# Order of the VectorE prologue: the first one-hot tables against the weight spread, in a DLRM tower kernel with hand-written semaphores

A Trainium2 kernel in raw Bass, reviewed for correctness before it was run.

## The reference

~~~python
import numpy as np
import jax
import jax.numpy as jnp
def _softmax(x, axis=-1):
    return jax.nn.softmax(x, axis=axis)
def _gelu(x):
    return jax.nn.gelu(x, approximate=True)
def _silu(x):
    return jax.nn.silu(x)
def _sigmoid(x):
    return jax.nn.sigmoid(x)
def _layernorm(x, axis=-1, eps=1e-05):
    m = jnp.mean(x, axis=axis, keepdims=True)
    v = jnp.var(x, axis=axis, keepdims=True)
    return (x - m) / jnp.sqrt(v + eps)
def _scatter_add(tgt, idx, src, axis=0):
    return tgt.at[idx].add(src)
def _segment_sum(src, seg, n):
    return jax.ops.segment_sum(src, seg, n)
kernel_name = 'mk_dlrm_tower_d1_rec_r8_2d8ee4'
def setup_inputs(seed: int=0):
    np.random.seed(seed)
    _w = jnp.asarray
    def _rec_inputs():
        import jax
        import jax.numpy as jnp
        _tk = jax.random.key(seed)
        dense_ctx = jax.random.normal(jax.random.fold_in(_tk, 190), (2048, 16), jnp.float32)
        ids = jnp.stack([jax.random.randint(jax.random.fold_in(_tk, 200 + f), (2048,), 0, v, jnp.int32) for f, v in enumerate([12500, 1250, 1250, 125000, 1000, 1250, 12500, 1000, 12500, 125000, 1000, 12500, 1250, 1000, 125000, 1000])], axis=1)
        tbl_0 = 0.05 * jax.random.normal(jax.random.fold_in(_tk, 500 + 0), (12500, 16), jnp.float32)
        tbl_1 = 0.05 * jax.random.normal(jax.random.fold_in(_tk, 500 + 1), (1250, 16), jnp.float32)
        tbl_2 = 0.05 * jax.random.normal(jax.random.fold_in(_tk, 500 + 2), (1250, 16), jnp.float32)
        tbl_3 = 0.05 * jax.random.normal(jax.random.fold_in(_tk, 500 + 3), (125000, 16), jnp.float32)
        tbl_4 = 0.05 * jax.random.normal(jax.random.fold_in(_tk, 500 + 4), (1000, 16), jnp.float32)
        tbl_5 = 0.05 * jax.random.normal(jax.random.fold_in(_tk, 500 + 5), (1250, 16), jnp.float32)
        tbl_6 = 0.05 * jax.random.normal(jax.random.fold_in(_tk, 500 + 6), (12500, 16), jnp.float32)
        tbl_7 = 0.05 * jax.random.normal(jax.random.fold_in(_tk, 500 + 7), (1000, 16), jnp.float32)
        tbl_8 = 0.05 * jax.random.normal(jax.random.fold_in(_tk, 500 + 8), (12500, 16), jnp.float32)
        tbl_9 = 0.05 * jax.random.normal(jax.random.fold_in(_tk, 500 + 9), (125000, 16), jnp.float32)
        tbl_10 = 0.05 * jax.random.normal(jax.random.fold_in(_tk, 500 + 10), (1000, 16), jnp.float32)
        tbl_11 = 0.05 * jax.random.normal(jax.random.fold_in(_tk, 500 + 11), (12500, 16), jnp.float32)
        tbl_12 = 0.05 * jax.random.normal(jax.random.fold_in(_tk, 500 + 12), (1250, 16), jnp.float32)
        tbl_13 = 0.05 * jax.random.normal(jax.random.fold_in(_tk, 500 + 13), (1000, 16), jnp.float32)
        tbl_14 = 0.05 * jax.random.normal(jax.random.fold_in(_tk, 500 + 14), (125000, 16), jnp.float32)
        tbl_15 = 0.05 * jax.random.normal(jax.random.fold_in(_tk, 500 + 15), (1000, 16), jnp.float32)
        _rk = jax.random.fold_in(_tk, 7)
        r_x0 = -0.000233584 + 0.999828 * jax.random.normal(jax.random.fold_in(_rk, 101), (2048, 39, 16), jnp.float32)
        W_top1 = 0.0606339 * jax.random.normal(jax.random.fold_in(_tk, 801), (272, 512), jnp.float32)
        W_top2 = 0.0441942 * jax.random.normal(jax.random.fold_in(_tk, 802), (512, 256), jnp.float32)
        W_top3 = 0.0625 * jax.random.normal(jax.random.fold_in(_tk, 803), (256, 1), jnp.float32)
        b_top1 = jnp.zeros((512,), jnp.float32)
        b_top2 = jnp.zeros((256,), jnp.float32)
        return (dense_ctx, ids, tbl_0, tbl_1, tbl_2, tbl_3, tbl_4, tbl_5, tbl_6, tbl_7, tbl_8, tbl_9, tbl_10, tbl_11, tbl_12, tbl_13, tbl_14, tbl_15, r_x0, W_top1, b_top1, W_top2, b_top2, W_top3)
    dense_ctx, ids, tbl_0, tbl_1, tbl_2, tbl_3, tbl_4, tbl_5, tbl_6, tbl_7, tbl_8, tbl_9, tbl_10, tbl_11, tbl_12, tbl_13, tbl_14, tbl_15, r_x0, W_top1, b_top1, W_top2, b_top2, W_top3 = _rec_inputs()
    def _L0_rec_setup():
        import jax, jax.numpy as jnp
        import numpy as np
        B, S, F, D, K = (1024, 16, 39, 16, 16)
        key = jax.random.key(seed)
        k1, k2, k3, k4, k5 = jax.random.split(key, 5)
        xl = jax.random.normal(k1, (B, S, D), dtype=jnp.float32)
        x0 = jax.random.normal(k2, (B, F, D), dtype=jnp.float32)
        w = jnp.broadcast_to(jnp.eye(D, dtype=jnp.float32), (K, D, D)) + 0.02 * jax.random.normal(k3, (K, D, D), dtype=jnp.float32)
        alpha = jnp.ones((S * F, K), dtype=jnp.float32) + 0.02 * jax.random.normal(k4, (S * F, K), dtype=jnp.float32)
        hv = jnp.ones((K, D, 1), dtype=jnp.float32) + 0.02 * jax.random.normal(k5, (K, D, 1), dtype=jnp.float32)
        return {'xl': xl, 'x0': x0, 'w': w, 'alpha': alpha, 'hv': hv}
    _L0_rec_all = _L0_rec_setup()
    _L0_rec_in = {k: v for k, v in _L0_rec_all.items() if k in ('w', 'alpha', 'hv')}
    del _L0_rec_all
    return {'dense_ctx': dense_ctx, 'ids': ids, 'tbl_0': tbl_0, 'tbl_1': tbl_1, 'tbl_2': tbl_2, 'tbl_3': tbl_3, 'tbl_4': tbl_4, 'tbl_5': tbl_5, 'tbl_6': tbl_6, 'tbl_7': tbl_7, 'tbl_8': tbl_8, 'tbl_9': tbl_9, 'tbl_10': tbl_10, 'tbl_11': tbl_11, 'tbl_12': tbl_12, 'tbl_13': tbl_13, 'tbl_14': tbl_14, 'tbl_15': tbl_15, 'r_x0': r_x0, 'W_top1': W_top1, 'b_top1': b_top1, 'W_top2': W_top2, 'b_top2': b_top2, 'W_top3': W_top3, 'L0_rec_w': _L0_rec_in['w'], 'L0_rec_alpha': _L0_rec_in['alpha'], 'L0_rec_hv': _L0_rec_in['hv']}
def reference(dense_ctx, ids, tbl_0, tbl_1, tbl_2, tbl_3, tbl_4, tbl_5, tbl_6, tbl_7, tbl_8, tbl_9, tbl_10, tbl_11, tbl_12, tbl_13, tbl_14, tbl_15, r_x0, W_top1, b_top1, W_top2, b_top2, W_top3, L0_rec_w, L0_rec_alpha, L0_rec_hv):
    import jax
    import jax.numpy as jnp
    def _L0_rec_ref(xl, x0, w, alpha, hv):
        import jax, jax.numpy as jnp
        import numpy as np
        B, S, F, D, K = (1024, 16, 39, 16, 16)
        b, s, d = xl.shape
        f = x0.shape[1]
        A = jnp.repeat(x0, s, axis=1)
        Bm = jnp.repeat(xl, f, axis=2).reshape(b, s * f, d)
        out = jnp.einsum('bnh,bnd,nk,khd,kd->bkh', A, Bm, alpha, w, hv[..., 0])
        return out
    e = jnp.stack([tbl_0[ids[:, 0]], tbl_1[ids[:, 1]], tbl_2[ids[:, 2]], tbl_3[ids[:, 3]], tbl_4[ids[:, 4]], tbl_5[ids[:, 5]], tbl_6[ids[:, 6]], tbl_7[ids[:, 7]], tbl_8[ids[:, 8]], tbl_9[ids[:, 9]], tbl_10[ids[:, 10]], tbl_11[ids[:, 11]], tbl_12[ids[:, 12]], tbl_13[ids[:, 13]], tbl_14[ids[:, 14]], tbl_15[ids[:, 15]]], axis=1)
    z = _L0_rec_ref(e, r_x0, L0_rec_w, L0_rec_alpha, L0_rec_hv)
    z = z.reshape(z.shape[0], -1)
    h = jnp.concatenate([z, dense_ctx], axis=1)
    h = jnp.maximum(h @ W_top1 + b_top1, 0.0)
    h = jnp.maximum(h @ W_top2 + b_top2, 0.0)
    y = h @ W_top3
    return y
_drawn_inputs = setup_inputs
def setup_inputs(seed=0):
    import zlib
    import numpy as np
    out = dict(_drawn_inputs(seed))
    spreads = {'b_top1': (0.0, 0.1), 'b_top2': (0.0, 0.1)}
    factors = {}
    for name, (base, spread) in spreads.items():
        noise = np.random.default_rng([zlib.crc32(name.encode()), seed]).standard_normal(out[name].shape)
        drawn = base * np.exp(spread * noise) if base else spread * noise
        out[name] = jnp.asarray(drawn.astype(out[name].dtype))
    for name, factor in factors.items():
        out[name] = (out[name] * factor).astype(out[name].dtype)
    return out
~~~

## The kernel before

This version deadlocked:

~~~text
DeadlockException: Deadlock detected!
simulate(): machine quiescent with 6 timeline(s) still parked — deadlock:
  core 0 I-1262: parked on SemWait { wait: SyncWait { sync_type: semaphore, id: 147, ant_name: Some("rows_kept"), wait_mode: sem_ge_imm, wait_value: Some(2), wait_reg: None }, receive_overhead_ns: 4 }
  core 0 I-1893: parked on SemWait { wait: SyncWait { sync_type: semaphore, id: 132, ant_name: Some("v_spread"), wait_mode: sem_ge_imm, wait_value: Some(1), wait_reg: None }, receive_overhead_ns: 12 }
  core 0 I-320: parked on SemWait { wait: SyncWait { sync_type: semaphore, id: 148, ant_name: Some("e_spread"), wait_mode: sem_ge_imm, wait_value: Some(2), wait_reg: None }, receive_overhead_ns: 8 }
  core 0 I-75: parked on SemWait { wait: SyncWait { sync_type: semaphore, id: 139, ant_name: Some("m_summed"), wait_mode: sem_ge_imm, wait_value: Some(3), wait_reg: None }, receive_overhead_ns: 0 }
  core 0 I-794: parked on SemWait { wait: SyncWait { sync_type: semaphore, id: 146, ant_name: Some("hot_used"), wait_mode: sem_ge_imm, wait_value: Some(1), wait_reg: None }, receive_overhead_ns: 7 }
  core 0 I-796: parked on DeviceAcquire { device: Engine { engine: DVE, component: WAIT_STAGE }, role: OTHER, parts: DeviceParts { mask: 65535, mode: 0 } }
  Core 0: DVE waits for PE, PE waits for DVE.
  The program has branches, so an instruction said to be still to come may never run.
[cut]
~~~

~~~python
from contextlib import ExitStack
import concourse.bass as bass
from concourse import mybir
B, F, S, D, K = 2048, 39, 16, 16, 16
P = 128
BT = 4
CH = BT * P
NCH = B // CH
FT = (F + 7) // 8
HP = D // 2
QH = HP // 2
UNITS = 2 * FT
CW = 8
ZW = 2 * K
X_SLOTS = 5
VOCAB = [12500, 1250, 1250, 125000, 1000, 1250, 12500, 1000, 12500, 125000, 1000, 12500, 1250, 1000, 125000, 1000]
TP = 125
NEW = [[0, 1, 2, 3], [4, 5, 6], [7, 8, 9], [10, 11, 12, 13], [14, 15]]
HOT_FIRST = [[1, 2], [4, 5], [7], [10, 12, 13], [15]]
HOT_LATER = [[1], [4], [7], [10], [13]]
HOT = sum(HOT_LATER, []) + [f for f in sum(HOT_FIRST, []) if f not in sum(HOT_LATER, [])]
N_LATER = len(HOT_LATER)
N_HOT = len(HOT)
KT = {f: VOCAB[f] // TP for f in HOT}
KT_AT = {f: sum(KT[g] for g in HOT[:n]) for n, f in enumerate(HOT)}
KT_ALL = sum(KT.values())
H1, H2 = 512, 256
def _windows():
    found = []
    for ft in range(FT):
        fs = range(8 * ft, min(8 * ft + 8, F))
        found.append(next((base, inner) for base in range(S * D) for inner in range(4, 9)
                          if all(0 <= 256 * f // F - (base + 13 * (f % 8 // 2) + inner * (f % 2))
                                 and (256 * f + 255) // F - (base + 13 * (f % 8 // 2) + inner * (f % 2)) < CW
                                 for f in fs)))
    return found
WINDOWS = _windows()
def window_start(f):
    base, inner = WINDOWS[f // 8]
    return base + 13 * (f % 8 // 2) + inner * (f % 2)
EC = max(window_start(f) for f in range(8 * FT)) + CW
TABLES_0 = {-1: [(0, 0), (0, 1)], 0: [(0, 2)], 1: [(1, 0)], 2: [(0, 3)], 3: [(1, 1)], 4: [(0, 4)], 5: [(1, 2)],
            7: [(1, 3)], 9: [(1, 4)]}
WINS_0 = {-1: [(0, 0)], 0: [(0, 1)], 2: [(0, 2)], 4: [(0, 3)], 5: [(1, 0)], 6: [(0, 4)], 7: [(1, 1)], 9: [(1, 2)],
          10: [(1, 3)], 11: [(1, 4)]}
TABLES_N = {1: [(1, 0)], 3: [(1, 1)], 5: [(1, 2)], 7: [(1, 3)], 9: [(1, 4)]}
WINS_N = {5: [(1, 0)], 7: [(1, 1)], 9: [(1, 2)], 10: [(1, 3)], 11: [(1, 4)]}
def _sequence():
    tables, wins = [], []
    for slot in range(-1, UNITS + 2):
        for c, g in TABLES_0.get(slot, []):
            tables += [(c, f, slot) for f in (HOT_LATER if c else HOT_FIRST)[g]]
        wins += WINS_0.get(slot, [])
    return tables, wins
SEQ_TABLES, SEQ_WINS = _sequence()
def program(nc, t):
    fp32, bf16, fp16, i32 = mybir.dt.float32, mybir.dt.bfloat16, mybir.dt.float16, mybir.dt.int32
    ALU, ACT = mybir.AluOpType, mybir.ActivationFunctionType
    AX = mybir.AxisListType
    ctx = ExitStack()
    with ctx:
        def sb(name, shape, dt):
            return ctx.enter_context(nc.sbuf_tensor(name, shape, dt))
        def sem(name):
            return ctx.enter_context(nc.semaphore(name))
        banks = [ctx.enter_context(nc.psum_tensor(f"bank{n}", [P, 512], fp32)) for n in range(8)]
        z_bank, o_bank, v_bank, w_bank = banks[0:2], banks[2:4], banks[4], banks[5:8]
        ident = sb("ident", [P, P], fp32)
        h_mask = sb("h_mask", [P, 2 * P], fp32)
        k_mask = sb("k_mask", [P, K], fp32)
        row_no = sb("row_no", [P, KT_ALL], fp32)
        alpha = sb("alpha", [P, FT, K], fp32)
        alpha_r = sb("alpha_r", [P, 2, FT, K], fp32)
        alpha_p = sb("alpha_p", [P, 3, FT, K], bf16)
        w_dk = sb("w_dk", [P, 2, D], fp32)
        hv_dk = sb("hv_dk", [P, 2], fp32)
        v_dk = sb("v_dk", [P, 2, D], fp32)
        v_diag = sb("v_diag", [P, 2, 2 * P], fp32)
        m_w = sb("m_w", [P, FT, 2 * P], fp32)
        table = sb("table", [TP, KT_ALL, D], fp32)
        parts = sb("parts", [TP, KT_ALL, 3, D], bf16)
        ids_all = sb("ids_all", [P, B // P, S], i32)
        ids_now = sb("ids_now", [P, BT, S], i32)
        ids_flat = sb("ids_flat", [P, S * B // P], i32)
        ids_half = sb("ids_half", [P, S * B // P], fp16)
        ids_b = sb("ids_b", [TP, N_LATER, B], fp16)
        ids_b0 = sb("ids_b0", [TP, N_HOT - N_LATER, CH], fp16)
        onehot = sb("onehot", [TP, 2, max(KT.values()), CH], bf16)
        e = sb("e", [P, BT, EC], fp32)
        e_cols = sb("e_cols", [P, BT, FT * P], fp32)
        e_win = sb("e_win", [P, FT, CH], fp32)
        x0 = sb("x0", [P, X_SLOTS, QH * CH], fp32)
        prod = sb("prod", [P, 2, QH * CH], fp32)
        tower = sb("tower", [P, 8 * CH], fp32)
        h1 = tower[:, 0:4 * CH].rearrange("p (a c) -> p a c", a=H1 // P)
        h2 = tower[:, 4 * CH:6 * CH].rearrange("p (a c) -> p a c", a=H2 // P)
        z_t = tower[:, 6 * CH:8 * CH].rearrange("p (a c) -> p a c", a=2)
        n_win = FT * D * 64
        windows_c = tower[:, 0:n_win // 2].bitcast(bf16).rearrange("p (g d c) -> p g d c", g=FT, d=D)
        ab = tower[0:P // 2, n_win // 2:n_win // 2 + FT * 2 * P].rearrange("p (g c) -> p g c", g=FT)
        spare = x0[:, 3:5, :].rearrange("p a c -> p (a c)")
        rest = [spare[0:TP, n * KT_ALL * D:(n + 1) * KT_ALL * D].rearrange("p (k d) -> p k d", d=D) for n in range(2)]
        ab_t = spare[:, 2 * KT_ALL * D:2 * KT_ALL * D + FT * 2 * P].rearrange("p (g a c) -> p g a c", g=FT, a=2)
        ctx_t = sb("ctx_t", [D, B], fp32)
        w1_z = sb("w1_z", [P, 2, H1], fp32)
        w1_c = sb("w1_c", [D, H1], fp32)
        w2 = sb("w2", [P, H1 // P, H2], fp32)
        w3 = sb("w3", [P, H2 // P], fp32)
        b1 = sb("b1", [P, H1 // P], fp32)
        b2 = sb("b2", [P, H2 // P], fp32)
        y_row = sb("y_row", [1, CH], fp32)
        in_ids = sem("in_ids")
        in_ids_flat = sem("in_ids_flat")
        ids_stored = sem("ids_stored")
        in_ids_b = [sem(f"in_ids_b{n}") for n in range(N_HOT)]
        in_row_no = sem("in_row_no")
        in_small = sem("in_small")
        in_alpha = sem("in_alpha")
        in_win = sem("in_win")
        in_tables = sem("in_tables")
        in_tower = sem("in_tower")
        in_x0 = [sem(f"in_x0_{slot}") for slot in range(X_SLOTS)]
        gathered = [sem(f"gathered_{g}") for g in range(FT)]
        y_stored = sem("y_stored")
        ids_cast = sem("ids_cast")
        padded = sem("padded")
        v_made = sem("v_made")
        v_spread = sem("v_spread")
        alpha_split = sem("alpha_split")
        alpha_rest = sem("alpha_rest")
        ab_summed = sem("ab_summed")
        ab_kept = sem("ab_kept")
        ab_turned = sem("ab_turned")
        ab_t_kept = sem("ab_t_kept")
        m_summed = sem("m_summed")
        m_kept = sem("m_kept")
        split = sem("split")
        rest_made = sem("rest_made")
        ids_copied = sem("ids_copied")
        gathers_begun = sem("gathers_begun")
        hot_made = sem("hot_made")
        hot_used = sem("hot_used")
        rows_kept = sem("rows_kept")
        e_spread = sem("e_spread")
        win_turned = sem("win_turned")
        win_kept = sem("win_kept")
        prod_made = sem("prod_made")
        z_summed = sem("z_summed")
        z_kept = sem("z_kept")
        h1_summed = sem("h1_summed")
        h1_made = sem("h1_made")
        h2_summed = sem("h2_summed")
        h2_made = sem("h2_made")
        y_summed = sem("y_summed")
        y_kept = sem("y_kept")
        N_SMALL_LOADS, N_TOWER_LOADS = 5, 7
        def place_table(i, first, c, f):
            if first:
                return [s[:2] for s in SEQ_TABLES].index((c, f))
            return i * N_LATER + (len(SEQ_TABLES) - N_LATER + sum(HOT_LATER, []).index(f))
        def place_window(i, first, c, ft):
            if first:
                return SEQ_WINS.index((c, ft))
            return i * FT + (len(SEQ_WINS) - FT + ft)
        def hot_tables(i, first, slot):
            return [(c, f) for c, g in (TABLES_0 if first else TABLES_N).get(slot, [])
                    for f in (HOT_FIRST if c == 0 else HOT_LATER)[g]]
        def windows_of(first, slot):
            return (WINS_0 if first else WINS_N).get(slot, [])
        def spreads_that_read(i, first, ft):
            return place_window(i, first, 0, min(ft + 1, FT - 1)) + 1 if first else \
                (i - 1) * FT + (len(SEQ_WINS) - FT + min(ft + 1, FT - 1)) + 1
        def place_slot(first, c, f):
            return place_table(0, True, c, f) % 2 if first else sum(HOT_LATER, []).index(f) % 2
        def hot_free(i, first, c, f):
            if first:
                return place_table(0, True, c, f) - 1
            n = sum(HOT_LATER, []).index(f)
            return i * N_LATER + (len(SEQ_TABLES) - N_LATER + max(n - 1, 0))
        def group_of(f):
            return next(g for g in range(FT) if f in NEW[g])
        block = ctx.enter_context(nc.Block())
        @block.sync
        def _(sp):
            def load_x0(unit, slot):
                sp.dma_start(x0[:, slot, :], t["x0"][bass.ds(unit * 2 * CW, 2 * CW), :].unsqueeze(1).to_broadcast(
                    [2 * CW, CW, QH * CH])).then_inc(in_x0[slot], 16)
            sp.dma_start(ids_flat[:], t["ids_t"].rearrange("f (a b) -> (f a) b", b=S * B // P)).then_inc(in_ids_flat, 16)
            sp.dma_start(ids_all[:], t["ids"].rearrange("(t p) f -> p t f", p=P)).then_inc(in_ids, 16)
            sp.dma_start(alpha[:], t["alpha"].rearrange("(g p) k -> p g k", p=P)).then_inc(in_alpha, 16)
            sp.dma_start(windows_c, t["windows_c"]).then_inc(in_win, 16)
            sp.wait_ge(ids_stored, 16)
            for f in sum(HOT_FIRST, []):
                n = HOT.index(f)
                row = t["ids_half"][f:f + 1, :]
                if n < N_LATER:
                    sp.dma_start(ids_b[:, n, :], row.to_broadcast([TP, B])).then_inc(in_ids_b[n], 16)
                else:
                    sp.dma_start(ids_b0[:, n - N_LATER, :], row[:, 0:CH].to_broadcast([TP, CH])).then_inc(in_ids_b[n], 16)
            for unit in range(3):
                load_x0(unit, unit)
            sp.dma_start(w1_z[:], t["w1_z"].rearrange("(a p) n -> p a n", p=P)).then_inc(in_tower, 16)
            sp.dma_start(w1_c[:], t["w1_c"]).then_inc(in_tower, 16)
            sp.dma_start(ctx_t[:], t["ctx_t"]).then_inc(in_tower, 16)
            sp.dma_start(b1[:], t["b1"]).then_inc(in_tower, 16)
            sp.wait_ge(split, 3)
            sp.wait_ge(m_summed, (FT + 1) // 2)
            for unit in range(3, X_SLOTS):
                load_x0(unit, unit)
            sp.dma_start(w2[:], t["w2"].rearrange("(a p) n -> p a n", p=P)).then_inc(in_tower, 16)
            sp.dma_start(b2[:], t["b2"]).then_inc(in_tower, 16)
            sp.dma_start(w3[:], t["w3"]).then_inc(in_tower, 16)
            def reload_x0(i, u):
                sp.wait_ge(prod_made, i * UNITS + u + 1)
                load_x0(i * UNITS + u + X_SLOTS, u % X_SLOTS)
            with sp.Fori(0, NCH - 1) as i:
                for u in range(UNITS):
                    reload_x0(i, u)
            for u in range(UNITS - X_SLOTS):
                reload_x0(NCH - 1, u)
        @block.gpsimd
        def _(pool):
            def gathers(g, hot):
                for f in NEW[g]:
                    if f not in hot:
                        for bt in range(BT):
                            nc.gpsimd.indirect_dma_start(
                                out=e[:, bt, f * D:(f + 1) * D], out_offset=None, in_=t[f"tbl_{f}"][:, :],
                                in_offset=bass.IndirectOffsetOnAxis(ap=ids_now[:, bt, f:f + 1], axis=0)
                            ).then_inc(gathered[g], 16)
            def per_chunk(g):
                return 16 * BT * (len(NEW[g]) - len(HOT_LATER[g]))
            def in_first(g):
                return 16 * BT * (len(NEW[g]) - len(HOT_FIRST[g]))
            pool.wait_ge(in_ids, 16)
            nc.gpsimd.tensor_copy(ids_now[:], ids_all[:, 0:BT, :]).then_inc(ids_copied, 1)
            pool.wait_ge(ids_copied, 1)
            for g in range(FT):
                gathers(g, HOT_FIRST[g])
            def chunk_gathers(c, second):
                for g in range(FT):
                    fields = slice(NEW[g][0], NEW[g][-1] + 1)
                    pool.wait_ge(gathered[g], (c - 1) * per_chunk(g) + in_first(g))
                    pool.sem_inc(gathers_begun, 1)
                    nc.gpsimd.tensor_copy(ids_now[:, :, fields], ids_all[:, bass.ds(c * BT, BT), fields]).then_inc(ids_copied, 1)
                    pool.wait_ge(e_spread, spreads_that_read(c - 1, second, g))
                    pool.sem_inc(gathers_begun, 1)
                    pool.wait_ge(ids_copied, (c - 1) * FT + g + 2)
                    pool.sem_inc(gathers_begun, 1)
                    gathers(g, HOT_LATER[g])
            chunk_gathers(1, True)
            with pool.Fori(2, NCH) as c:
                chunk_gathers(c, False)
        @block.vector
        def _(dve):
            def make_hot(i, first, c, f):
                at = place_table(i, first, c, f)
                slot = place_slot(first, c, f)
                if not first or at >= 2:
                    dve.wait_ge(hot_used, hot_free(i, first, c, f))
                n = HOT.index(f)
                if first and c == 0:
                    dve.wait_ge(in_ids_b[n], 16)
                    ids = ids_b[:, n, 0:CH] if n < N_LATER else ids_b0[:, n - N_LATER, :]
                else:
                    ids = ids_b[:, n, bass.ds((i + 1) * CH, CH)]
                for k in range(KT[f]):
                    last = nc.vector.tensor_scalar(onehot[:, slot, k, :], ids, row_no[0:TP, KT_AT[f] + k:KT_AT[f] + k + 1],
                                                   None, ALU.is_equal)
                last.then_inc(hot_made, 1)
            def keep_rows(i, first, c, f):
                dve.wait_ge(hot_used, place_table(i, first, c, f) + 1)
                if not (first and c == 0):
                    dve.wait_ge(e_spread, spreads_that_read(i, first, group_of(f)))
                parts_ps = o_bank[place_slot(first, c, f)][:, 0:BT * 3 * D].rearrange("p (b s d) -> p b d s", b=BT, s=3)
                nc.vector.tensor_reduce(e[:, :, f * D:(f + 1) * D], parts_ps, AX.X, ALU.add).then_inc(rows_kept, 1)
            dve.wait_ge(in_ids_flat, 16)
            nc.vector.tensor_scalar(ids_half[:], ids_flat[:], 2048.0, None, ALU.min).then_inc(ids_cast, 1)
            nc.vector.memset(e[:, :, S * D:], 0.0).then_inc(padded, 1)
            for n in range(2):
                dve.wait_ge(alpha_split, n + 1)
                nc.vector.tensor_tensor(alpha_r[:, n, :, :], alpha[:] if n == 0 else alpha_r[:, 0, :, :],
                                        alpha_p[:, n, :, :], ALU.subtract).then_inc(alpha_rest, 1)
                if n == 0:
                    dve.wait_ge(alpha_rest, 1)
            for n in range(2):
                dve.wait_ge(split, n + 1)
                if n == 1:
                    dve.wait_ge(rest_made, 1)
                nc.vector.tensor_tensor(rest[n], table[:] if n == 0 else rest[0], parts[:, :, n, :],
                                        ALU.subtract).then_inc(rest_made, 1)
            dve.wait_ge(in_row_no, 16)
            pending = []
            def keep_pending(i, first, keep_if):
                for item in [x for x in pending if keep_if(x)]:
                    pending.remove(item)
                    keep_rows(i, first, item[1], item[2])
            def make_tables(i, first, slot):
                for c, f in hot_tables(i, first, slot):
                    if first:
                        place = place_table(0, True, c, f)
                        keep_pending(i, first, lambda x: x[0] <= place - 2)
                    else:
                        place = sum(HOT_LATER, []).index(f)
                    make_hot(i, first, c, f)
                    pending.append((place, c, f, slot))
            make_tables(0, True, -1)
            dve.wait_ge(in_small, 16 * N_SMALL_LOADS)
            for a in range(2):
                last = nc.vector.tensor_scalar(v_dk[:, a, :], w_dk[:, a, :], hv_dk[:, a:a + 1], None, ALU.mult)
            last.then_inc(v_made, 1)
            dve.wait_ge(v_made, 1)
            for a in range(2):
                last = nc.vector.tensor_tensor(
                    v_diag[:, a, :].rearrange("p (g k h) -> p g k h", g=HP, k=K),
                    v_dk[:, a, :].rearrange("p (g h) -> p g h", g=HP).unsqueeze(2).to_broadcast([P, HP, K, 2]),
                    k_mask[:].unsqueeze(1).unsqueeze(3).to_broadcast([P, HP, K, 2]), ALU.mult)
            last.then_inc(v_spread, 1)
            for ft in range(0, FT, 2):
                n = min(2, FT - ft)
                dve.wait_ge(m_summed, ft // 2 + 1)
                src = w_bank[ft // 2][:, 0:n * 2 * P].rearrange("p (a c) -> p a c", a=n)
                nc.vector.tensor_tensor(m_w[:, ft:ft + n, :], src, h_mask[:].unsqueeze(1).to_broadcast([P, n, 2 * P]),
                                        ALU.mult).then_inc(m_kept, 1)
            keep_pending(0, True, lambda x: True)
            def chunk_units(i, first, more):
                for u in range(UNITS):
                    ft = u // 2
                    dve.wait_ge(in_x0[u % X_SLOTS], i * 32 + 16 * (u // X_SLOTS + 1))
                    if u % 2 == 0:
                        dve.wait_ge(win_kept, place_window(i, True, 0, ft) + 1 if first
                                    else (i - 1) * FT + (len(SEQ_WINS) - FT + ft) + 1)
                    if not first or u >= 2:
                        dve.wait_ge(z_summed, i * UNITS + u - 1)
                    nc.vector.tensor_tensor(
                        prod[:, u % 2, :].rearrange("p (q b) -> p q b", q=QH),
                        x0[:, u % X_SLOTS, :].rearrange("p (q b) -> p q b", q=QH),
                        e_win[:, ft, :].unsqueeze(1).to_broadcast([P, QH, CH]), ALU.mult).then_inc(prod_made, 1)
                    if more:
                        make_tables(i, first, u)
                        keep_pending(i, first, lambda x: x[3] < u)
                if more:
                    keep_pending(i, first, lambda x: True)
            chunk_units(0, True, True)
            with dve.Fori(1, NCH - 1) as i:
                chunk_units(i, False, True)
            chunk_units(NCH - 1, False, False)
        @block.scalar
        def _(act):
            act.dma_start(row_no[:], t["row_no"]).then_inc(in_row_no, 16)
            for f in HOT:
                act.dma_start(table[:, KT_AT[f]:KT_AT[f] + KT[f], :],
                              t[f"tbl_{f}"].rearrange("(p k) d -> p k d", p=TP)).then_inc(in_tables, 16)
            act.wait_ge(ids_cast, 1)
            act.dma_start(t["ids_half"].rearrange("f (a b) -> (f a) b", b=S * B // P), ids_half[:]).then_inc(ids_stored, 16)
            act.dma_start(ident[:], t["ident"]).then_inc(in_small, 16)
            act.dma_start(k_mask[:], t["k_mask"]).then_inc(in_small, 16)
            act.dma_start(h_mask[:], t["h_mask"]).then_inc(in_small, 16)
            act.dma_start(w_dk[:], t["w_dk"].rearrange("(a p) h -> p a h", p=P)).then_inc(in_small, 16)
            act.dma_start(hv_dk[:], t["hv_dk"]).then_inc(in_small, 16)
            act.wait_ge(in_alpha, 16)
            nc.scalar.copy(alpha_p[:, 0, :, :], alpha[:]).then_inc(alpha_split, 1)
            for n in range(2):
                act.wait_ge(alpha_rest, n + 1)
                nc.scalar.copy(alpha_p[:, n + 1, :, :], alpha_r[:, n, :, :]).then_inc(alpha_split, 1)
            act.wait_ge(in_tables, 16 * N_HOT)
            nc.scalar.copy(parts[:, :, 0, :], table[:]).then_inc(split, 1)
            for n in range(2):
                act.wait_ge(rest_made, n + 1)
                nc.scalar.copy(parts[:, :, n + 1, :], rest[n]).then_inc(split, 1)
            for ft in range(0, FT, 2):
                n = min(2, FT - ft)
                act.wait_ge(ab_summed, ft // 2 + 1)
                nc.scalar.copy(ab[:, ft:ft + n, :].rearrange("p a c -> p (a c)"),
                               w_bank[ft // 2][0:P // 2, 0:n * 2 * P]).then_inc(ab_kept, 1)
            for ft in range(0, FT, 2):
                n = min(2, FT - ft)
                act.wait_ge(ab_turned, ft // 2 + 1)
                src = (o_bank + [v_bank])[ft // 2][:, 0:n * P].rearrange("p (m c) -> p m c", c=CW)
                nc.scalar.copy(ab_t[:, ft:ft + n, :, :].rearrange("p a s (f h c) -> p (a s f) h c", h=2, c=CW),
                               src.unsqueeze(2).to_broadcast([P, n * 2 * 8, 2, CW])).then_inc(ab_t_kept, 1)
            def spread_e(i, first, c, ft):
                hot = (HOT_FIRST if first and c == 0 else HOT_LATER)[ft]
                act.wait_ge(rows_kept, place_table(i, first, c, hot[-1]) + 1)
                begun = BT * (len(NEW[ft]) - len(HOT_FIRST[ft]))
                if not (first and c == 0):
                    begun = (i + 1) * (BT * (len(NEW[ft]) - len(HOT_LATER[ft]))) + begun
                act.wait_ge(gathered[ft], begun * 16)
                if first and c == 0:
                    act.wait_ge(padded, 1)
                else:
                    act.wait_ge(win_turned, place_window(0, True, 0, ft) + 1 if first
                                else (i - 1) * FT + (len(SEQ_WINS) - FT + ft) + 1)
                base, inner = WINDOWS[ft]
                for lo in range(2):
                    for bt in range(BT):
                        src = bass.AP(e, bt * EC + base + inner * lo, [[BT * EC, P], [13, 4], [0, 2], [1, CW]])
                        dst = bass.AP(e_cols, bt * FT * P + ft * P + 2 * CW * lo,
                                      [[BT * FT * P, P], [4 * CW, 4], [CW, 2], [1, CW]])
                        last = nc.scalar.copy(dst, src)
                last.then_inc(e_spread, 1)
            def keep_windows(i, first, c, ft):
                act.wait_ge(win_turned, place_window(i, first, c, ft) + 1)
                if not (first and c == 0):
                    act.wait_ge(prod_made, i * UNITS + 2 * ft + 2)
                nc.scalar.copy(e_win[:, ft, :], v_bank[:]).then_inc(win_kept, 1)
            spread_e(0, True, 0, 0)
            keep_windows(0, True, 0, 0)
            act.wait_ge(in_tower, 16 * N_TOWER_LOADS)
            def chunk_rest(i, first, more):
                def windows(slot, spread_only=False, keep_only=False):
                    for c, ft in (windows_of(first, slot) if more or slot < 0 else []):
                        if not keep_only:
                            spread_e(i, first, c, ft)
                        if not spread_only:
                            keep_windows(i, first, c, ft)
                def keep_z(half):
                    act.wait_ge(z_summed, i * UNITS + UNITS - 1 + half)
                    nc.scalar.copy(z_t[:, half, :], z_bank[half][:]).then_inc(z_kept, 1)
                for u in range(UNITS - 1):
                    windows(u)
                windows(UNITS - 1, spread_only=True)
                keep_z(0)
                keep_z(1)
                windows(UNITS - 1, keep_only=True)
                windows(UNITS)
                for m in range(H1 // P):
                    act.wait_ge(h1_summed, i * (H1 // P) + m + 1)
                    nc.scalar.activation(h1[:, m, :], w_bank[m % 3][:], ACT.Relu, bias=b1[:, m:m + 1]).then_inc(h1_made, 1)
                windows(UNITS + 1, spread_only=True)
                for n in range(H2 // P):
                    act.wait_ge(h2_summed, i * (H2 // P) + n + 1)
                    nc.scalar.activation(h2[:, n, :], w_bank[n + 1][:], ACT.Relu, bias=b2[:, n:n + 1]).then_inc(h2_made, 1)
                windows(UNITS + 1, keep_only=True)
                act.wait_ge(y_summed, i + 1)
                if not first:
                    act.wait_ge(y_stored, i * 16)
                nc.scalar.copy(y_row[:], w_bank[0][0:1, :]).then_inc(y_kept, 1)
                act.wait_ge(y_kept, i + 1)
                act.dma_start(t["out"][bass.ds(i, 1), :], y_row[:]).then_inc(y_stored, 16)
            chunk_rest(0, True, True)
            with act.Fori(1, NCH - 1) as i:
                chunk_rest(i, False, True)
            chunk_rest(NCH - 1, False, False)
            act.wait_ge(y_stored, 16 * NCH)
        @block.tensor
        def _(pe):
            def table_rows(i, first, slot):
                for c, f in hot_tables(i, first, slot):
                    at = place_table(i, first, c, f)
                    pe.wait_ge(hot_made, at + 1)
                    if not first or at >= 2:
                        pe.wait_ge(rows_kept, hot_free(i, first, c, f))
                    half = place_slot(first, c, f)
                    for bt in range(BT):
                        for k in range(KT[f]):
                            last = nc.tensor.matmul(o_bank[half][:, bt * 3 * D:(bt + 1) * 3 * D],
                                                    onehot[:, half, k, bt * P:(bt + 1) * P],
                                                    parts[:, KT_AT[f] + k, :, :].rearrange("p s d -> p (s d)"),
                                                    start=k == 0, stop=k == KT[f] - 1)
                    last.then_inc(hot_used, 1)
            def turn_windows(i, first, slot):
                for c, ft in windows_of(first, slot):
                    at = place_window(i, first, c, ft)
                    pe.wait_ge(e_spread, at + 1)
                    if not first or at >= 1:
                        pe.wait_ge(win_kept, at)
                    for bt in range(BT):
                        last = nc.tensor.transpose(v_bank[:, bt * P:(bt + 1) * P], e_cols[:, bt, ft * P:(ft + 1) * P], ident[:])
                    last.then_inc(win_turned, 1)
            pe.wait_ge(alpha_split, 3)
            pe.wait_ge(in_win, 16)
            for ft in range(FT):
                for d in range(D):
                    at = (ft % 2) * 2 * P + d * K
                    for n in range(3):
                        last = nc.tensor.matmul(w_bank[ft // 2][0:P // 2, at:at + K], windows_c[:, ft, d, :],
                                                alpha_p[:, n, ft, :], start=n == 0, stop=n == 2)
                if ft % 2 or ft == FT - 1:
                    last.then_inc(ab_summed, 1)
            pe.wait_ge(in_small, 16 * N_SMALL_LOADS)
            for ft in range(FT):
                if ft % 2 == 0:
                    pe.wait_ge(ab_kept, ft // 2 + 1)
                for a in range(2):
                    at = (ft % 2 * 2 + a) * (P // 2)
                    last = nc.tensor.transpose((o_bank + [v_bank])[ft // 2][:, at:at + P // 2],
                                               ab[:, ft, a * P:(a + 1) * P], ident[0:P // 2, 0:P // 2])
                if ft % 2 or ft == FT - 1:
                    last.then_inc(ab_turned, 1)
            pe.wait_ge(v_spread, 1)
            for ft in range(FT):
                if ft % 2 == 0:
                    pe.wait_ge(ab_t_kept, ft // 2 + 1)
                at = ft % 2 * 2 * P
                for a in range(2):
                    last = nc.tensor.matmul(w_bank[ft // 2][:, at:at + 2 * P], ab_t[:, ft, a, :], v_diag[:, a, :],
                                            start=a == 0, stop=a == 1)
                if ft % 2 or ft == FT - 1:
                    last.then_inc(m_summed, 1)
            pe.wait_ge(split, 3)
            table_rows(0, True, -1)
            turn_windows(0, True, -1)
            pe.wait_ge(m_kept, (FT + 1) // 2)
            def contract(i, u):
                ft, half = divmod(u, 2)
                pe.wait_ge(prod_made, i * UNITS + u + 1)
                for q in range(QH):
                    at = (QH * half + q) * ZW
                    last = nc.tensor.matmul(z_bank[half][q * ZW:(q + 1) * ZW, :], m_w[:, ft, at:at + ZW],
                                            prod[:, u % 2, q * CH:(q + 1) * CH], start=ft == 0, stop=ft == FT - 1)
                last.then_inc(z_summed, 1)
            def tower_all(i, first, more):
                def layer1(m, steps):
                    for step in steps:
                        if step == 0 and m == 0 and not first:
                            pe.wait_ge(y_kept, i)
                        if step == 0 and m == 3:
                            pe.wait_ge(h1_made, i * (H1 // P) + 1)
                        if step < 2:
                            w, x = w1_z[:, step, m * P:(m + 1) * P], z_t[:, step, :]
                        else:
                            w, x = w1_c[:, m * P:(m + 1) * P], ctx_t[:, bass.ds(i * CH, CH)]
                        last = nc.tensor.matmul(w_bank[m % 3][:], w, x, start=step == 0, stop=step == 1)
                    return last
                if first:
                    pe.wait_ge(in_tower, 16 * N_TOWER_LOADS)
                pe.wait_ge(z_kept, i * 2 + 1)
                for m in range(2):
                    layer1(m, (0, 2))
                if more:
                    turn_windows(i, first, UNITS)
                pe.wait_ge(z_kept, i * 2 + 2)
                for m in range(2):
                    layer1(m, (1,)).then_inc(h1_summed, 1)
                for m in range(2, H1 // P):
                    layer1(m, (0, 2, 1)).then_inc(h1_summed, 1)
                for n in range(H2 // P):
                    for m in range(H1 // P):
                        if n == 0 and m in (0, 3):
                            pe.wait_ge(h1_made, i * (H1 // P) + max(m, 2) + 1)
                        last = nc.tensor.matmul(w_bank[n + 1][:], w2[:, m, n * P:(n + 1) * P], h1[:, m, :],
                                                start=m == 0, stop=m == H1 // P - 1)
                    last.then_inc(h2_summed, 1)
                if more:
                    turn_windows(i, first, UNITS + 1)
                for n in range(H2 // P):
                    pe.wait_ge(h2_made, i * (H2 // P) + n + 1)
                    last = nc.tensor.matmul(w_bank[0][0:1, :], w3[:, n:n + 1], h2[:, n, :], start=n == 0, stop=n == 1)
                last.then_inc(y_summed, 1)
            def chunk_all(i, first, more):
                for u in range(UNITS):
                    contract(i, u)
                    if more:
                        if first:
                            turn_windows(i, first, u)
                        table_rows(i, first, u)
                        if not first:
                            turn_windows(i, first, u)
                tower_all(i, first, more)
            chunk_all(0, True, True)
            with pe.Fori(1, NCH - 1) as i:
                chunk_all(i, False, True)
            chunk_all(NCH - 1, False, False)
def _constants():
    import ml_dtypes
    import numpy as np
    part = np.arange(P)
    windows_c = np.zeros((P, FT, D, 8, CW), ml_dtypes.bfloat16)
    for f in range(F):
        for g in range(256):
            j, d = divmod(g, D)
            windows_c[(f % 8) * 16 + j, f // 8, d, f % 8, (256 * f + g) // F - window_start(f)] = 1.0
    h_mask = ((part[:, None] // CW) % 2 == np.arange(2 * P)[None, :] % 2).astype(np.float32)
    k_mask = (part[:, None] % K == np.arange(K)[None, :]).astype(np.float32)
    row_no = np.concatenate([part[:, None] * KT[f] + np.arange(KT[f])[None, :] for f in HOT], axis=1).astype(np.float32)
    return {"windows_c": windows_c.reshape(P, FT, D, 64), "h_mask": h_mask, "k_mask": k_mask,
            "row_no": row_no, "ident": np.eye(P, dtype=np.float32)}
def kernel(**inputs):
    import numpy as np
    import concourse.bacc as bacc
    from concourse.bass_utils import run_bass_kernel_spmd
    a = {name: np.asarray(value) for name, value in inputs.items()}
    w1 = a["W_top1"]
    x0 = np.concatenate([a["r_x0"], np.zeros((B, 8 * FT - F, D), np.float32)], axis=1)
    x0 = x0.reshape(NCH, CH, FT, 8, 2, QH, 2).transpose(0, 2, 4, 3, 6, 5, 1)
    arrays = _constants()
    arrays.update({f"tbl_{f}": a[f"tbl_{f}"] for f in range(S)})
    arrays.update({
        "ids": a["ids"], "ids_t": a["ids"].T, "x0": x0.reshape(NCH * UNITS * 2 * CW, QH * CH), "ctx_t": a["dense_ctx"].T,
        "alpha": np.concatenate([a["L0_rec_alpha"], np.zeros((P * FT - S * F, K), np.float32)]),
        "w_dk": a["L0_rec_w"].transpose(2, 0, 1).reshape(D * K, D),
        "hv_dk": a["L0_rec_hv"].transpose(1, 0, 2).reshape(2, P).T,
        "w1_z": w1[0:K * D].reshape(K, HP, 2, H1).transpose(1, 0, 2, 3).reshape(K * D, H1), "w1_c": w1[K * D:],
        "b1": a["b_top1"].reshape(H1 // P, P).T, "w2": a["W_top2"], "b2": a["b_top2"].reshape(H2 // P, P).T,
        "w3": a["W_top3"].reshape(H2 // P, P).T,
    })
    arrays = {f"{name}_dram": np.ascontiguousarray(value) for name, value in arrays.items()}
    nc = bacc.Bacc("TRN2", target_bir_lowering=False, num_devices=1)
    t = {name.removesuffix("_dram"): nc.dram_tensor(name, value.shape, mybir.dt.from_np(value.dtype), kind="ExternalInput").ap()
         for name, value in arrays.items()}
    t["ids_half"] = nc.dram_tensor("ids_half_dram", (S, B), mybir.dt.float16).ap()
    out = nc.dram_tensor("out_dram", (B, 1), mybir.dt.float32, kind="ExternalOutput").ap()
    t["out"] = out.rearrange("(c b) o -> c (b o)", c=NCH)
    program(nc, t)
    return run_bass_kernel_spmd(nc, [arrays], core_ids=[0]).results[0]["out_dram"]
~~~

## The change

The kernel builds small-vocabulary embedding rows on TensorE from one-hot matrices and fetches the other rows with indirect DMAs, then contracts them with `x0` and runs the three-layer tower, four chunks of 512 rows. Two one-hot buffers and two PSUM banks alternate between tables, so VectorE must collect an early table before it builds the third. The edit moves `make_tables(0, True, -1)` behind the `v_dk`/`v_diag` work. TensorE then gets `v_spread`, finishes the `m_w` products and reaches its first `table_rows` while VectorE builds the tables.

~~~diff
--- before.py
+++ after.py
@@ -303,9 +303,8 @@
                     else:
                         place = sum(HOT_LATER, []).index(f)
                     make_hot(i, first, c, f)
                     pending.append((place, c, f, slot))
-            make_tables(0, True, -1)
             dve.wait_ge(in_small, 16 * N_SMALL_LOADS)
             for a in range(2):
                 last = nc.vector.tensor_scalar(v_dk[:, a, :], w_dk[:, a, :], hv_dk[:, a:a + 1], None, ALU.mult)
             last.then_inc(v_made, 1)
@@ -315,8 +314,9 @@
                     v_diag[:, a, :].rearrange("p (g k h) -> p g k h", g=HP, k=K),
                     v_dk[:, a, :].rearrange("p (g h) -> p g h", g=HP).unsqueeze(2).to_broadcast([P, HP, K, 2]),
                     k_mask[:].unsqueeze(1).unsqueeze(3).to_broadcast([P, HP, K, 2]), ALU.mult)
             last.then_inc(v_spread, 1)
+            make_tables(0, True, -1)
             for ft in range(0, FT, 2):
                 n = min(2, FT - ft)
                 dve.wait_ge(m_summed, ft // 2 + 1)
                 src = w_bank[ft // 2][:, 0:n * 2 * P].rearrange("p (a c) -> p a c", a=n)
~~~

## The check

The check is the build for the chip, then a run in the instruction-level simulator with its race detector on. The run must end, and the outputs must be finite and agree with the reference within bounds. The ways it can end:

A. it passes
B. a data race: two accesses to the same memory (SBUF, PSUM or DRAM) that nothing orders, a PSUM bank conflict among them
C. a semaphore race: a wait that different increments can meet, or an increment or clear that is not ordered with a wait and can change what the wait sees
D. deadlock or hang: instructions wait on each other for ever, whether the build finds the cycle, the simulator stops, or the run times out
E. NaN or inf turns up in an output or on the way
F. wrong values: finite, but they differ from the reference by more than the check allows
G. a read of memory that was never written or still holds another tile's data, or an access out of bounds
H. the build refuses the kernel: no space, an operand or instruction that the hardware rules do not allow, or a check of the builder such as low-precision accumulation
I. the chip stops the program with an error

## The review, before the run

**The old cycle.** Slot -1 holds four tables (fields 1, 2, 4, 5, places 0–3). Place 2 triggers `keep_rows` of place 0, which waits `hot_used` >= 1. TensorE reaches `table_rows` only after `pe.wait_ge(v_spread, 1)`. With `v_spread` now raised first, TensorE completes `m_summed` = 3 without VectorE, then does places 0 and 1. VectorE keeps 0, builds 2, keeps 1, builds 3. TensorE's waits `rows_kept` >= 1 and >= 2 are met. `m_kept` and the last two keeps follow. The cycle is gone.

**Rest of chunk 0.** The 14 table places and 10 window places were walked slot by slot. Every `hot_used`, `rows_kept`, `e_spread`, `win_kept` and `z_summed` wait has its producer earlier. The loop trips use places 14+ and 10+, and `hot_free` handles the 18→19 reuse of slot 0. No further deadlock was found.

**Safe.**
- `x0` slots 3–4 (`rest`, `ab_t`) are reloaded only after `split` 3 and `m_summed` 3. Each slot has its own semaphore, with 32 per chunk.
- `tower` is reused after TensorE has read `windows_c` and `ab`.
- `o_bank`, `v_bank` and `w_bank` are handed over by semaphore at each change of engine.
- The `z_bank` groups sit in separate quadrants, so `start` does not clear a neighbour. `start` in `table_rows` only follows finished groups.
- fp16 ids clipped at 2048 are exact for vocabularies up to 1250. The three bf16 parts are accurate enough.
- `e_cols` is fully written, and the padding of `e` is zeroed.

**Least trust: `HOT_LATER` against `NEW`.** `HOT_LATER = [[1], [4], [7], [10], [13]]`, but `NEW[3] = [10, 11, 12, 13]` and `NEW[4] = [14, 15]`. Field 13 is listed under group 4 and belongs to group 3. `gathers(g, hot)` gathers every `f not in hot` of its own group, so it skips only fields in that group's own list.

1. From chunk 1 on, group 3 gathers 11, 12 **and 13**. VectorE also writes field 13 at place 13 (slot 9) through `keep_rows(0, True, 1, 13)`. Both target `e[:, :, 208:224]`.
   - Each side waits `e_spread` >= 6 (`spreads_that_read` of group 3), which orders both after chunk 0's readers but not against each other.
   - VectorE never waits on `gathered[3]`. Up to then ScalarE has waited only for its first 64, so `hot_used` >= 14 carries no such order either. This is an unordered write against a write.

2. ScalarE's `spread_e(0, True, 1, 3)` reads columns up to 210, which are in field 13. It waits `rows_kept` >= 13 (field 10, place 12), not 14. VectorE's write of field 13 is therefore unordered with this read.

3. Group 4 gathers two fields, 8 DMAs or 128 per chunk. `per_chunk(4)` gives 16·4·(2−1) = 64. After chunk 1 the total is 64 + 128 = 192, while ScalarE waits for 128.
   - Eight of twelve gathers can satisfy the wait, so fields 14 and 15 may be read while still landing.
   - The pool's chunk 2 wait of 128 is short too, so `ids_now` can be overwritten under a live gather.
   - The Trainium skill's DMA page says of a shared semaphore that later transfers' partial completions can fill an earlier wait's count.

The order of discovery favours item 1. `spread_e` for window (1,4) itself waits `rows_kept` >= 14, so VectorE's conflicting write of field 13 precedes the short `gathered[4]` wait. Both writers of field 13 carry nearly the same values, so a plain run might hide item 1. The race detector would not.

The edit cures the deadlock it aimed at and lets the run reach chunk 1's tables, where field 13 has two unordered writers.

Chances: A 0.08, B 0.71, C 0.11, D 0.05, E 0.01, F 0.02, G 0.01, H 0.01, I 0.00.

Forecast: B.

## The result

The version failed with a data race.

~~~text
RaceCondition: Single-core race (core 0)
WRITE(e) without proper synchronization with prior op WRITE(e) that updates gathered_3 to 208, but this WRITE only waited on gathered_3 >= 64. The prior op is SDMA packets on SWDGE queue 0 (qPoolDynamic) engines 0,1,2,3,4,5,6,7,8,9,10,11,12,13,14,15 (#64 on engine 0).
Prior Instruction I-454 :  PL DMACopy out=[dt.float32@e_set+208:[[1052, 128], [1, 16]]] in=[dt.float32@tbl_13_dram_set:[[16, 1000], [1, 16]], dt.int32@ids_now_set+13:[[64, 128], [1, 1]], R[Pool_last_index_452]] queue=qPoolDynamic mode=Copy oob_is_err=True cce_op=AluOpType.bypass single_packet=False ant_dge_precooked=False  update:S[gathered_3]+=16
Current Instruction I-991 : DVE TensorReduce wait:S[e_spread]>=6 out=[dt.float32@e_set+208:[[1052, 128], [263, 4], [1, 16]]] in=[dt.float32@bank3_set:[[512, 128], [48, 4], [1, 16], [16, 3]]] op=AluOpType.add axis=AxisListType.X  update:S[rows_kept]++1
~~~

## The repair

A later version passed the same check. Against the failing version:

~~~diff
--- before.py
+++ after.py
@@ -17,7 +17,7 @@
 TP = 125
 NEW = [[0, 1, 2, 3], [4, 5, 6], [7, 8, 9], [10, 11, 12, 13], [14, 15]]
 HOT_FIRST = [[1, 2], [4, 5], [7], [10, 12, 13], [15]]
-HOT_LATER = [[1], [4], [7], [10], [13]]
+HOT_LATER = [[1], [4], [7], [10], [15]]
 HOT = sum(HOT_LATER, []) + [f for f in sum(HOT_FIRST, []) if f not in sum(HOT_LATER, [])]
 N_LATER = len(HOT_LATER)
 N_HOT = len(HOT)
~~~

## Why

**The lines at fault.** `NEW` places field 13 in group 3 (`[10, 11, 12, 13]`) and field 15 in group 4 (`[14, 15]`). `HOT_LATER = [[1], [4], [7], [10], [13]]` lists field 13 under group 4. The kernel uses these lists as if each hot field belonged to the group of the same index. `gathers(g, hot)` skips a field only if it is in that group's own list, and the counts subtract `len(HOT_LATER[g])` from `len(NEW[g])`.

So from chunk 1 on, field 13 has two writers. GpSimd gathers it, because `HOT_LATER[3]` holds only 10. VectorE also writes it through `keep_rows`, because `TABLES_0` and `TABLES_N` map slot 9 to `(1, 4)`, which yields field 13. Both write `e[:, :, 208:224]`.

**The message, counted out.** In chunk 0, group 3 gathers only field 11: four DMAs, so `gathered_3` stands at 64. In chunk 1 it gathers 11, 12 and 13. Four DMAs for 11, four for 12 and the first for 13 make nine, and 64 + 9·16 = 208. That is I-454, writing `e` at column 208 from `tbl_13`.

I-991 is `keep_rows(0, True, 1, 13)`. It is table place 13, odd, so it reads `o_bank[1]`, the `bank3` of the message. Its wait is `spreads_that_read(0, True, 3)`: window (0,4) is sixth in `SEQ_WINS`, giving `e_spread >= 6`.

GpSimd waits for the same value before the gathers, so that wait orders neither writer against the other. What reaches VectorE is ScalarE's wait for chunk 0's 64. The detector says exactly this: the write "only waited on gathered_3 >= 64".

**Why it appears only now.** `HOT_LATER` was the same in the version before. There VectorE waited in `make_tables(0, True, -1)` for `hot_used` >= 1. TensorE waited for `v_spread`, which VectorE raises later in its code, before its first `table_rows`. The move broke that cycle and let the run reach chunk 1's field 13. The move did not create the race.

**The repair.** Its one line puts 15 in place of 13.
- Field 13 is now written only by the gather after chunk 0. Chunk 1's gather of it waits for `e_spread` >= 6, and spread (0,3) had itself waited for chunk 0's rows of field 13.
- Field 15 is written only by `keep_rows`, because `gathers(4, [15])` issues field 14 alone.
- `per_chunk(4)` = 64 now matches the four gathers really issued. Before, eight were issued, 128 per chunk.
- From chunk 1 on, spread (c, 3) reads columns up to 210, inside field 13. It waits for `gathered[3]`, which now covers field 13's only writer.

This removes the second writer rather than silencing the check. Both vocabularies are 1000, so `KT` and the buffer sizes do not change, and the other tables follow from `HOT`. The repaired version keeps the moved line and passes, so the deadlock is cured as well.

**Not settled.** The run stopped at the first race. Whether the detector would also have reported the unordered read by spread (1,3), or the short waits on `gathered[4]`, was not run.

## On a chip

It can go wrong there, by the code's own counts. The reported pair writes nearly equal values for the same rows, so alone it would hardly show, but the same list also makes the waits on `gathered[4]` short: from chunk 2 on, ScalarE waits for 64c + 64 while earlier chunks already bring 128c − 64, so fields 14 and 15 can be read before that chunk's rows arrive. The Trainium skill's DMA page says that only the full semaphore count shows that data has landed; no chip run is shown.

## The review in hindsight

The review named the cause and the letter. The deciding step was to compare the two lists member by member: "Field 13 is listed under group 4 and belongs to group 3." It then asked what each writer of field 13 waits for, and found `e_spread` >= 6 on both sides and only the first 64 of `gathered[3]` behind VectorE. The tool's message repeats both numbers.

It also placed the report well. Spread (1,4) waits for `rows_kept` >= 14, so VectorE's write of field 13 comes before that short `gathered[4]` wait.

One gap is in item 3, which works out ScalarE's wait for chunk 1 only ("Eight of twelve gathers can satisfy the wait"). Carried over the loop, the shortfall grows by 64 per chunk, and from chunk 2 the wait is met without any gather of that chunk. That is the stronger harm, and two lines of arithmetic on `begun` show it.

## What to carry to other kernels

When parallel lists are indexed by the same group, check that every member of one list belongs to the matching entry of the other; a misplaced member can add a second writer and can falsify a count taken from `len()`, as it did for group 4 here. For each slice with two possible writers, name the wait that orders them: two waits on the same earlier reader order neither against the other. After a change that cures a deadlock, review the code that the earlier run never reached, because its faults are still untested.
